# A change to a kernel

A Trainium2 kernel in raw Bass. Each change is traced through the code before it is run; then its result is given, and at the end why.

## The inputs

From the reference program:

~~~python
kernel_name = 'mk_flamingo_gated_d4_seqx_r4_1551c4'
~~~

The reference program's inputs, by name, type and shape:

~~~text
x: float32 [2, 1024, 256]
ctx_1024: float32 [2, 77, 256]
mask_BxS2_bf1: bool [2, 77]
g_xattn: float32 [4]
g_ffn: float32 [4]
L0_xattn_fm_w: float32 [16, 16]
L0_xattn_fm_b: float32 [16]
L0_xattn_fc_w: float32 [256, 512]
L0_xattn_fc_b: float32 [256]
L0_ffn_wg_red: float32 [16, 256]
L0_ffn_wg: float32 [8, 16]
L0_ffn_w1: float32 [8, 256, 1024]
L0_ffn_b1: float32 [8, 1024]
L0_ffn_w2: float32 [8, 1024, 256]
L0_ffn_b2: float32 [8, 256]
L1_xattn_W_lin: float32 [512, 256]
L1_xattn_b_lin: float32 [256]
L1_xattn_W_gate: float32 [512, 256]
L1_xattn_b_gate: float32 [256]
L1_ffn_gate_w: float32 [8, 256]
L1_ffn_w_gate: float32 [8, 256, 352]
L1_ffn_w_up: float32 [8, 256, 352]
L1_ffn_w_down: float32 [8, 352, 256]
L1_ffn_sw_gate: float32 [256, 352]
L1_ffn_sw_up: float32 [256, 352]
L1_ffn_sw_down: float32 [352, 256]
L1_ffn_shared_gate_w: float32 [1, 256]
L2_xattn_WQ: float32 [16, 256, 64]
L2_xattn_WK: float32 [16, 256, 64]
L2_xattn_WV: float32 [16, 256, 64]
L2_xattn_WO: float32 [1024, 256]
L2_ffn_w1: float32 [1024, 256]
L2_ffn_conv_w: float32 [1024, 1, 3]
L2_ffn_conv_b: float32 [1024]
L2_ffn_w2: float32 [256, 1024]
L3_xattn_g_x: float32 [256]
L3_xattn_b_x: float32 [256]
L3_xattn_g_l: float32 [256]
L3_xattn_b_l: float32 [256]
L3_xattn_Wq: float32 [256, 1024]
L3_xattn_Wkv: float32 [256, 2048]
L3_xattn_Wout: float32 [1024, 256]
L3_xattn_g_o: float32 [256]
L3_xattn_b_o: float32 [256]
L3_ffn_cn_w1: float32 [256, 256]
L3_ffn_cn_b1: float32 [256]
L3_ffn_cn_w2: float32 [256, 128]
L3_ffn_cn_b2: float32 [128]
L3_ffn_cn_w3: float32 [128, 64]
L3_ffn_cn_b3: float32 [64]
L3_ffn_cn_w4: float32 [64, 1]
L3_ffn_cn_b4: float32 [1]
L3_ffn_gc_w1: float32 [256, 128]
L3_ffn_gc_b1: float32 [128]
L3_ffn_gc_w2: float32 [128, 64]
L3_ffn_gc_b2: float32 [64]
L3_ffn_gc_w3: float32 [64, 1]
L3_ffn_gc_b3: float32 [1]
L3_ffn_adaptive_range: float32 [1]
~~~

## The kernel

This version passes the check below. Parts that the changes do not touch are left out, as marked.

~~~python
from contextlib import ExitStack
import numpy as np
import concourse.bass as bass
from concourse import mybir
F32 = mybir.dt.float32
BF16 = mybir.dt.bfloat16
U8 = mybir.dt.uint8
U32 = mybir.dt.uint32
ALU = mybir.AluOpType
ACT = mybir.ActivationFunctionType
AX = mybir.AxisListType
P = 128
B, S, D = 2, 1024, 256
T = B * S
NT = T // P
NB = T // 512
KD = D // P
C = 77
# ... lines 19 to 28 left out
TS = 256
# ... lines 30 to 32 left out
DH = 64
KV = C + S
NKT = -(-KV // P)
KL = KV - (NKT - 1) * P
MAGIC = float(3 * 2 ** 22)
NEG = -1.0e30
EPS_LN = 1e-5
ALL_STAGES = (0, 1, 2, 3, 4, 5, 6, 7)
def build(nc, A, out, stages=ALL_STAGES):
    ctx = ExitStack()
    with ctx:
        def sb(name, shape, dt=F32):
            return ctx.enter_context(nc.sbuf_tensor(name, shape, dt))
        def sem(name):
            return ctx.enter_context(nc.semaphore(name))
        X = sb("x_res", [P, NT, D])
        XN = sb("xn_tok", [P, NT, D])
        XNT = sb("xn_feat", [P, KD, T])
        CT = sb("ctx_feat", [P, KD, B * C])
        CX = sb("ctx_tok", [C, B, D])
        ident = sb("ident", [P, P])
        identb = sb("identb", [P, P], BF16)
        ones = sb("ones", [P, P])
        gates = sb("gates", [P, 8])
        tg = sb("tg", [P, 8])
        sgn = sb("sgn", [P, 4])
        lnst = sb("lnst", [P, NT, 6])
        lnmv = sb("lnmv", [P, NT, 2])
# ... lines 61 to 71 stand in the diff
            words = n if dt == F32 else n // 2
            v = region[0:rows, at:at + words]
            if dt != F32:
                v = v.bitcast(dt)
            if len(shape) == 2:
                v = v.rearrange("p (a b) -> p a b", a=shape[0])
            if len(shape) == 3:
                v = v.rearrange("p (a b c) -> p a b c", a=shape[0], b=shape[1])
            return v
# ... lines 81 to 162 left out
        xnf = XN[:, :, :].rearrange("p a b -> p (a b)")
        s5_q1f = [cut(AR, 4096 + D * i, D) for i in range(2)]
        s5_q1 = cut(AR, 4608, 2, D, dt=BF16)
        s5_hp = [cut(xnf, 1028 * i, S + 2) for i in range(2)]
        s5_cw = cut(small, 256, HID2 // P, 4)
        s5_n = cut(small, 288, 16)
# ... lines 169 to 191 stand in the diff
        s7_w4 = cut(WO, 832, 1, rows=64)
        s7_w4b = cut(WO, 840, P, rows=64)
        s7_g1 = cut(WO, 1000, KD, P)
        s7_g2 = cut(WO, 1256, 64)
# ... lines 196 to 213 left out
        const_in = sem("const_in")
        stage_end = sem("stage_end")
# ... lines 216 to 229 stand in the diff
        dn_mm, dn_add = sem("dn_mm"), sem("dn_add")
        op0_sb, gv_sb = sem("op0_sb"), sem("gv_sb")
# ... lines 232 to 241 left out
        t5_tr, t5_q, t5_q2, t5_tr2, t5_q2t, t5_o, t5_add = (
            sem("t5_tr"), sem("t5_q"), sem("t5_q2"), sem("t5_tr2"), sem("t5_q2t"), sem("t5_o"), sem("t5_add"))
# ... lines 244 to 250 stand in the diff
        n7_mm, n7_act, n7_dve = sem("n7_mm"), sem("n7_act"), sem("n7_dve")
# ... lines 252 to 265 left out
        def meet(eng, s):
            eng.drain().then_inc(stage_end, 1)
            eng.wait_ge(stage_end, 4 * ends[s])
        ln_no = {}
# ... lines 270 to 276 stand in the diff
                xn_no[ln_no[s] + j] = m
# ... lines 278 to 282 left out
        at_no = {s: i for i, s in enumerate(x for x in stages if x in (0, 4))}
# ... lines 284 to 291 stand in the diff
            def ld(dst, src, s):
                sp.dma_start(dst, src).then_inc(s, 16)
            for b in range(4):
                ld(X[:, 4 * b:4 * b + 4, :], A["x"].rearrange("(t p) d -> p t d", p=P)[:, 4 * b:4 * b + 4, :], const_in)
# ... lines 296 to 301 left out
            def before(s):
                i = stages.index(s)
                if i >= 2:
                    sp.wait_ge(stage_end, 4 * (i - 1))
            def now(s):
                i = stages.index(s)
                if i >= 1:
                    sp.wait_ge(stage_end, 4 * i)
            def vo_trip(s):
# ... lines 311 to 313 left out
                for u in range(4):
                    b, half = u // 2, u % 2
                    sp.wait_ge(vo_sb, B * H * a + 8 * (u + 1))
# ... lines 317 to 358 left out
            for s in stages:
# ... lines 360 to 396 left out
                elif s == 5:
                    ld(s5_w1, A["s5_w1t"].rearrange("(k p) n -> p k n", p=P), w_in[5])
# ... lines 399 to 414 stand in the diff
                                     (s7_w3, A["s7_w3"]), (s7_w4, A["s7_w4"]),
# ... lines 416 to 418 left out
            sp.wait_ge(stage_end, 4 * len(stages))
            for b in range(4):
                sp.dma_start(out.rearrange("(t p) d -> p t d", p=P)[:, 4 * b:4 * b + 4, :], X[:, 4 * b:4 * b + 4, :]).then_inc(out_done, 16)
            sp.wait_ge(out_done, 64)
        @block.tensor
        def _(pe):
            def mm(o, lhsT, rhs, start=True, stop=True, **kw):
                return pe.matmul(o, lhsT, rhs, start=start, stop=stop, **kw)
            def layer_norm(n, tr):
                for g in range(4):
                    pe.wait_ge(ln_xn, NT * xn_no[n] + 4 * g + 4)
# ... lines 430 to 538 left out
            def expert_tiles(st):
                n_up = HID0 // P if st == 1 else 3
                wts = s1_w if st == 1 else s3_w
                def turn(i):
# ... lines 543 to 545 left out
                    for k in range(KD):
                        for j in range(SUB):
                            c0 = k * TS + j * P
# ... lines 549 to 551 left out
                for i in range(SLOTS[st] + 1):
                    if i < SLOTS[st]:
# ... lines 554 to 556 left out
                        for m in range(n_up):
# ... lines 558 to 563 left out
                            else:
                                rows = I1C[m]
                                for half in range(2):
                                    for k in range(KD):
                                        c0 = half * I1 + m * P
# ... lines 569 to 614 left out
            def stage3():
# ... lines 616 to 626 left out
                for i in range(NB + 1):
                    if i < NB:
# ... lines 629 to 631 left out
                        for m, rows in enumerate(I1C):
# ... lines 633 to 635 left out
                            for half in range(2):
                                for k in range(KD):
                                    c0 = half * I1 + m * P
# ... lines 639 to 654 left out
            def stage2():
# ... lines 656 to 675 left out
                for t in range(NT):
# ... lines 677 to 679 left out
                    for k in range(4):
                        src = XNT if k < 2 else s2_wct
                        last = mm(PS[:, 6 + t % 2, :], src[:, k % 2, t * P:(t + 1) * P], s2_w[:, k], start=(k == 0), stop=(k == 3))
                    last.then_inc(x2_mm, 1)
            def stage5():
                pe.wait_ge(q5_n, 1)
                mm(PS[:, 0, 0:2], ones[:, :], s5_n[:, 0:2]).then_inc(q5_s, 1)
                for t in range(NT):
# ... lines 688 to 690 left out
                    bank = PS[:, 1 + t % 3, :].bitcast(BF16)
# ... lines 692 to 697 left out
                for b in range(B):
                    for m in range(8):
# ... lines 700 to 705 left out
                        for half in range(2):
                            for k in range(KD):
                                c0 = b * S + half * 512
# ... lines 709 to 713 left out
                    for i in range(10):
# ... lines 715 to 721 left out
                        if 1 <= i <= 8:
# ... lines 723 to 726 left out
                            bank = PS[:, u % 2, :].bitcast(BF16)
# ... lines 728 to 738 left out
            def stage6():
                layer_norm(ln_no[6] + 1, tr_no[6])
                pe.wait_ge(cn6_x, 1)
                for k in range(KD):
                    for b in range(B):
# ... lines 744 to 820 stand in the diff
                pe.wait_ge(m7, 1)
# ... lines 822 to 871 left out
        def _(act):
            chain = [0]
            def link(ins):
                chain[0] += 1
                ins.then_inc(act_chain, 1)
                act.wait_ge(act_chain, chain[0])
# ... lines 878 to 985 left out
            def stage5():
                layer_norm(ln_no[5])
                for t in range(NT):
                    act.wait_ge(q5_tr, t + 1)
                    act.activation(s5_qt[:, :, t * P:(t + 1) * P], PS[:, 1 + t % 3, :].bitcast(BF16)[:, 0:D].rearrange("p (k n) -> p k n", k=KD), ACT.Copy).then_inc(q5_t, 1)
                    if t % 4 == 3:
                        g = t // 4
                        act.activation(s5_srow[:, g * 512:(g + 1) * 512], PS[:, 4 + g, :], ACT.Copy).then_inc(q5_r, 1)
                for b in range(B):
                    for m in range(9):
                        n = 8 * b + m
                        if m < 8:
# ... lines 998 to 1000 left out
                            act.activation(s5_y[:, m], s5_hp[n % 2][:, 1:S + 1], ACT.Identity, bias=s5_cw[:, m, 3:4], scale=s5_cw[:, m, 1:2]).then_inc(h5_y0, 1)
# ... lines 1002 to 1004 left out
                    for i in range(9):
                        t = 8 * b + i
                        if i < 8:
# ... lines 1008 to 1010 left out
                            act.activation(s5_q2[:, t % 2], s5_q2f[t % 2], ACT.Copy, bias=-MAGIC).then_inc(t5_q2, 1)
                        if i >= 1:
                            u = t - 1
                            act.wait_ge(t5_tr2, u + 1)
                            if u >= 2:
# ... lines 1016 to 1022 stand in the diff
                act.wait_ge(ln_var, n0 + 3)
                act.activation(lnsd[0:C, 0:B], lnve[0:C, 0:B], ACT.Sqrt).then_inc(ln_std, 1)
                act.wait_ge(cn6_tr, 1)
                for k in range(KD):
                    last = act.activation(s6_cnt[:, k], PS[:, k, 0:B * C], ACT.Identity, bias=s6_gb[:, 1, k:k + 1], scale=s6_gb[:, 0, k:k + 1])
# ... lines 1028 to 1068 stand in the diff
                act.wait_ge(gc7_mm, 1)
                act.activation(s7_gh1, PS[:, 0, 0:B], ACT.Gelu, bias=s7_b[:, 4:5]).then_inc(gc7, 1)
                act.wait_ge(gc7_mm, 2)
                act.activation(s7_gh2[0:64], PS[0:64, 1, 0:B], ACT.Gelu, bias=s7_b[0:64, 5:6]).then_inc(gc7, 1)
                act.wait_ge(gc7_mm, 3)
                act.activation(s7_gf, PS[:, 2, 0:B], ACT.Sigmoid, bias=s7_b[:, 7:8]).then_inc(gc7, 1)
# ... lines 1075 to 1102 left out
        def _(pool):
# ... lines 1104 to 1108 left out
            for st in zeroed:
                n = SLOTS[st] * SUB
                pool.dma_start(xs_dram[st].rearrange("(p a) d -> p a d", p=P), zero[:, :].unsqueeze(1).broadcast_to([P, n, D])).then_inc(zero_out, 16)
            def expert_tiles(st):
# ... lines 1113 to 1124 left out
                for t in range(NT):
                    for j in range(top):
                        dst = XN[:, t, :] if j == 0 else s3_y2[:, t]
                        pool.indirect_dma_start(dst, None, ys_dram[st], bass.IndirectOffsetOnAxis(ap=pos_i[:, j, t:t + 1], axis=0))\
                            .then_inc(per["yg_in", st], 16)
# ... lines 1130 to 1135 stand in the diff
            chain = [0]
            def link(ins):
                chain[0] += 1
                ins.then_inc(dve_chain, 1)
                dve.wait_ge(dve_chain, chain[0])
            def layer_norm(n, tr=None, src=X, gb=None):
# ... lines 1142 to 1147 left out
                dve.tensor_scalar(lnve[:, :], lnmv[:, :, 1], EPS_LN, None, ALU.add).then_inc(ln_var, 1)
                dve.wait_ge(ln_std, n + 1)
                link(dve.reciprocal(lnrs[:, :], lnsd[:, :]))
                for t in range(NT):
                    dve.tensor_scalar(XN[:, t, :], src[:, t, :], lnmv[:, t, 0:1], lnrs[:, t:t + 1], ALU.subtract, ALU.mult).then_inc(ln_xn, 1)
                if tr is None:
                    dve.wait_ge(ln_xn, NT * (xn_no[n] + 1))
# ... lines 1155 to 1412 left out
            def stage5():
# ... lines 1414 to 1443 left out
                for b in range(B):
                    for m in range(9):
                        n = 8 * b + m
                        if m < 8:
# ... lines 1448 to 1450 left out
                            dve.tensor_tensor(s5_hp[n % 2][:, 1:S + 1], PS[:, 2 * (n % 2):2 * (n % 2) + 2, :].rearrange("p a n -> p (a n)"),
                                              s5_srow[:, b * S:(b + 1) * S], ALU.mult).then_inc(h5_hp, 1)
                        if m >= 1:
# ... lines 1454 to 1457 left out
                            dve.scalar_tensor_tensor(out=y, in0=s5_hp[u % 2][:, 2:S + 2], scalar=s5_cw[:, m - 1, 2:3], in1=y, op0=ALU.mult, op1=ALU.add).then_inc(h5_y1, 1)
                    for i in range(10):
# ... lines 1460 to 1473 left out
                        if i >= 2:
                            u = t - 2
                            link(dve.tensor_scalar(s5_o2[:, u:u + 1], s5_o2[:, u:u + 1], tg[:, 6:7], None, ALU.mult))
                            dve.wait_ge(t5_o, u + 1)
# ... lines 1478 to 1484 stand in the diff
                for b in range(B):
                    last = dve.bn_stats(lnst[0:C, b, :], CX[:, b, :])
# ... lines 1487 to 1490 left out
                dve.tensor_scalar(lnve[0:C, 0:B], lnmv[0:C, 0:B, 1], EPS_LN, None, ALU.add).then_inc(ln_var, 1)
                link(dve.tensor_copy(s6_mbf, s6_mb))
                link(dve.tensor_scalar(s6_mbf, s6_mbf, -1.0, -NEG, ALU.add, ALU.mult))
                dve.wait_ge(ln_std, n0 + 3)
                link(dve.reciprocal(lnrs[0:C, 0:B], lnsd[0:C, 0:B]))
# ... lines 1496 to 1563 stand in the diff
                dve.wait_ge(ln_fv, 4 * (tr_no[7] + 1))
                dve.wait_ge(w_in[7], 16 * 8)
                link(dve.tensor_reduce(s7_mean, XNT[:, :, :].rearrange("p k (b n) -> p k b n", b=B), AX.X, ALU.add))
                dve.tensor_scalar(s7_g3b, ones[0:64, :], s7_g3, None, ALU.mult)
                dve.tensor_scalar(s7_w4b, ones[0:64, :], s7_w4, None, ALU.mult)
                dve.tensor_scalar(s7_mean, s7_mean, 1.0 / S, None, ALU.mult).then_inc(m7, 1)
# ... lines 1570 to 1586 left out
                for t in range(NT):
                    dve.wait_ge(f7_tr, t + 1)
                    dve.scalar_tensor_tensor(out=X[:, t, :], in0=PS[:, t % 8, 0:D], scalar=tg[:, 7:8], in1=X[:, t, :], op0=ALU.mult, op1=ALU.add).then_inc(f7_add, 1)
            todo = {0: stage0, 1: stage1, 2: stage2, 3: stage3, 4: stage4, 5: stage5, 6: stage6, 7: stage7}
# ... lines 1591 to 1596 stand in the diff
def layouts(i):
# ... lines 1598 to 1678 left out
~~~

## The check

Each version is built for the chip and then run in the instruction-level simulator with its race detector on. The run must end, and the outputs must be finite and agree with the reference within bounds. A version can fail by a data race, a semaphore race, a deadlock, NaN or inf, wrong values, a read of memory that it has not written, or a refusal by the build. The simulator fills memory that was never written with NaN and refuses most reads of bytes that still belong to an earlier tile.

## Change 1, to the kernel above

~~~diff
--- before.py
+++ after.py
@@ -61,11 +61,13 @@
         lnve = sb("lnve", [P, NT])
         lnsd = sb("lnsd", [P, NT])
         lnrs = sb("lnrs", [P, NT])
-        WE = sb("w_even", [P, 10240])
+        WE = sb("w_even", [P, 9216])
         WO = sb("w_odd", [P, 8192])
         AR = sb("arena", [P, 16384])
         small = sb("small", [P, 640])
         zero = sb("zero_row", [P, D])
+        onesb = sb("onesb", [P, P], BF16)
+        OT = sb("out_feat", [P, 4, S])
         PS = ctx.enter_context(nc.psum_tensor("ps", [P, 8, 512], F32))
         def cut(region, at, *shape, rows=P, dt=F32):
             n = int(np.prod(shape))
@@ -169,23 +171,31 @@
         s5_am, s5_sc, s5_is = cut(small, 304, NT), cut(small, 320, NT), cut(small, 336, NT)
         s5_m2, s5_c2, s5_o2 = cut(small, 352, NT), cut(small, 368, NT), cut(small, 384, NT)
         s6_wout = cut(WE, 0, 8, D)
-        s6_wc = [[cut(WE, 2048 + 768 * i + 256 * j, KD, P) for j in range(3)] for i in range(2)]
-        s6_q = [cut(AR, 3280 * i, S) for i in range(2)]
-        s6_k = [cut(AR, 3280 * i + 1024, 1104) for i in range(2)]
-        s6_v = [cut(AR, 3280 * i + 2128, NKT, P) for i in range(2)]
-        s6_p = [cut(AR, 6560 + 1104 * i, 1104) for i in range(2)]
-        s6_pt = [cut(AR, 8768 + 1152 * i, NKT, P) for i in range(2)]
-        s6_o = [cut(AR, 11072 + 128 * i, P) for i in range(2)]
-        s6_ot = [cut(AR, 11328 + 128 * i, P) for i in range(2)]
-        s6_cn = cut(AR, 11584, B, D, rows=C)
-        s6_cnt = cut(AR, 12096, KD, B * C)
-        s6_mb = AR[0:1, 12416:12416 + 40].bitcast(U8)[:, 0:B * C]
-        s6_mbf = cut(AR, 12480, B * C, rows=1)
-        s6_out = XN
+        s6_wq, s6_wk, s6_wv = (cut(WE, 2048 * (i + 1), KD, 8 * P) for i in range(3))
+        s6_gob = cut(WE, 8192, 2, D)
+        s6_kx = [cut(WE, 8704 + 154 * i, 2, C) for i in range(2)]
+        s6_mkb = cut(WE, 9012, B, 2 * C, dt=BF16)
+        s6_p = [[cut(WO, 1536 + 1104 * (2 * i + h), 1104) for h in range(2)] for i in range(2)]
+        s6_q = [cut(WO, 5952 + 1024 * i, S) for i in range(2)]
+        s6_pt = [[cut(AR, 4608 * i + 2304 * h, NKT, 2 * P) for h in range(2)] for i in range(2)]
+        s6_k = [cut(AR, 9216 + 1024 * i, S) for i in range(2)]
+        s6_v = [cut(AR, 11264 + 1152 * i, NKT, P) for i in range(2)]
+        s6_r = [cut(AR, 13568 + 256 * i, 2 * P) for i in range(2)]
+        s6_rb = [cut(AR, 14080 + 256 * i, 4, DH) for i in range(2)]
+        s6_z = [cut(AR, 14592 + 512 * i, 2, D) for i in range(2)]
+        s6_cnt = cut(AR, 15616, KD, B * C)
+        s6_mb = AR[0:1, 15924:15924 + 40].bitcast(U8)[:, 0:B * C]
+        s6_mbf = cut(AR, 15968, B * C, rows=1)
+        s6_cn = cut(AR, 0, B, D, rows=C)
+        s6_ot = [cut(xnf, S * c, S) for c in range(4)] + [OT[:, c, :] for c in range(4)]
         s6_gb = cut(small, 400, 4, KD)
-        s6_gob = cut(WE, 3600, 2, D)
-        s6_mx, s6_sm, s6_rc = cut(small, 420, 2), cut(small, 424, 4), cut(small, 434, 2)
-        s6_sc = PS[:, 0:3, :].rearrange("p a n -> p (a n)")[:, 0:KV]
+        s6_cm, s6_nm = cut(small, 420, 2, 2), cut(small, 424, 2, 2)
+        s6_sm, s6_rc = cut(small, 428, 2, 4), cut(small, 436, 2, 4)
+        psf = PS[:, :, :].rearrange("p a n -> p (a n)")
+        s6_sc = [psf[:, 0:KV], psf[:, 5 * 512 - KV:5 * 512]]
+        s6_main = [psf[:, 0:S], psf[:, 3 * 512:3 * 512 + S]]
+        at2 = PS[:, 2, 0:C]
+        s6_both = bass.AP(tensor=at2.tensor, offset=at2.offset, ap=[at2.ap[0], [512 - C, 2], [1, C]])
         s7_w1 = cut(WO, 0, KD, D)
         s7_w2 = cut(WO, 512, KD, P)
         s7_w3 = cut(WO, 768, 64)
@@ -216,14 +226,14 @@
         memset_done = sem("memset_done")
         dve_chain = sem("dve_chain")
         act_chain = sem("act_chain")
-        wa_in = {s: sem(f"wa{s}_in") for s in (1, 3, 6)}
+        wa_in = {s: sem(f"wa{s}_in") for s in (1, 3)}
         w_in = [sem(f"w{s}_in") for s in range(8)]
         ln_var, ln_std, ln_xn = sem("ln_var"), sem("ln_std"), sem("ln_xn")
         ln_tr, ln_fa, ln_fv = sem("ln_tr"), sem("ln_fa"), sem("ln_fv")
         prep_mm, prep_sb = sem("prep_mm"), sem("prep_sb")
         vo_mm, vo_sb, vo_in = sem("vo_mm"), sem("vo_sb"), sem("vo_in")
         vo_out = [sem(f"vo_out{u}") for u in range(4)]
-        we_in = {(s, i): sem(f"we{s}_{i}_in") for s, i in ((3, 1), (6, 0), (6, 1))}
+        we_in = {(s, i): sem(f"we{s}_{i}_in") for s, i in ((3, 1),)}
         at_s, at_sub, at_exp, at_p = sem("at_s"), sem("at_sub"), sem("at_exp"), sem("at_p")
         at_tr, at_pta, at_ptv, at_o, at_add = (sem("at_tr"), sem("at_pta"), sem("at_ptv"), sem("at_o"), sem("at_add"))
         gt_mm, gt_sb = sem("gt_mm"), sem("gt_sb")
@@ -244,7 +254,8 @@
         c6_mm, c6_sb = sem("c6_mm"), sem("c6_sb")
         a6_s, a6_mx, a6_p, a6_tr, a6_o, a6_on = (
             sem("a6_s"), sem("a6_mx"), sem("a6_p"), sem("a6_tr"), sem("a6_o"), sem("a6_on"))
-        o6_tr, o6_t, o6_mm, o6_add = sem("o6_tr"), sem("o6_t"), sem("o6_mm"), sem("o6_add")
+        a6_rb, o6_mm, o6_z, o6_sd = sem("a6_rb"), sem("o6_mm"), sem("o6_z"), sem("o6_sd")
+        z6_in, m6_sb, g6_sb, x6_b = sem("z6_in"), sem("m6_sb"), sem("g6_sb"), sem("x6_b")
         q5_n, q5_s, q5_w, q5_r = sem("q5_n"), sem("q5_s"), sem("q5_w"), sem("q5_r")
         cn6_x, cn6_tr, cn6_f, a6_pta, a6_ptv = sem("cn6_x"), sem("cn6_tr"), sem("cn6_f"), sem("a6_pta"), sem("a6_ptv")
         m7, gc7_mm, gc7, f7_tr, f7_add = sem("m7"), sem("gc7_mm"), sem("gc7"), sem("f7_tr"), sem("f7_add")
@@ -270,7 +281,7 @@
         n = 0
         for s in stages:
             ln_no[s] = n
-            n += 1 if s != 6 else 4
+            n += 1 if s != 6 else 3
         xn_no, m = {}, 0
         for s in stages:
             for j in range(2 if s == 6 else 1):
@@ -284,8 +295,17 @@
         gt_no = {s: i for i, s in enumerate(x for x in stages if x in (1, 3))}
         up_base = {1: 0, 3: E0 * NB if 1 in stages else 0}
         dn_base = {1: 0, 3: NT if 1 in stages else 0}
-        def c6_done(g):
-            return 8 + min(g // 2, 120)
+        NU = 128
+        t6_no, t6_sb, done = {}, {}, {"act": 0, "dve": 0}
+        for u in range(NU + 2):
+            batch = [(4, u - 2)] if u >= 2 else []
+            batch += [(i, u - 1) for i in range(4)] if 1 <= u <= NU else []
+            batch += [("r", (u - 2) // 2)] if u % 2 == 0 and u >= 2 else []
+            for key in batch:
+                eng = "dve" if key[0] in (2, 3) else "act"
+                done[eng] += 1
+                t6_no[key] = len(t6_no)
+                t6_sb[t6_no[key]] = (eng, done[eng])
         block = ctx.enter_context(nc.Block())
         @block.sync
         def _(sp):
@@ -399,16 +419,13 @@
                     ld(s5_w2, A["s5_w2t"].rearrange("(m p) d -> p m d", p=P), w_in[5])
                     ld(s5_cw, A["s5_cw"], w_in[5])
                 elif s == 6:
+                    ld(s6_gb, A["s6_gb"], w_in[6])
+                    ld(s6_mb, A["mask"], w_in[6])
+                    ld(s6_gob, A["s6_gob"].partition_broadcast(P), w_in[6])
+                    ld(s6_wq, A["s6_wq"].rearrange("(k p) n -> p k n", p=P), w_in[6])
+                    ld(s6_wk, A["s6_wk"].rearrange("(k p) n -> p k n", p=P), w_in[6])
+                    ld(s6_wv, A["s6_wv"].rearrange("(k p) n -> p k n", p=P), w_in[6])
                     ld(s6_wout, A["s6_wout"].rearrange("(c p) d -> p c d", p=P), w_in[6])
-                    ld(s6_gb, A["s6_gb"], w_in[6])
-                    ld(s6_gob, A["s6_gob"].partition_broadcast(P), w_in[6])
-                    now(6)
-                    ld(s6_mb, A["mask"], w_in[6])
-                    for c in range(8):
-                        if c >= 2:
-                            sp.wait_ge(c6_mm, 16 * (c - 1))
-                        for j in range(3):
-                            ld(s6_wc[c % 2][j], A[("s6_wq", "s6_wk", "s6_wv")[j]].rearrange("(k p) n -> p k n", p=P)[:, :, c * P:(c + 1) * P], we_in[6, c % 2])
                 elif s == 7:
                     for dst, src in ((s7_w1, A["s7_w1"].rearrange("(k p) n -> p k n", p=P)),
                                      (s7_w2, A["s7_w2"].rearrange("(k p) n -> p k n", p=P)),
@@ -744,77 +761,121 @@
                         last = pe.transpose(PS[:, k, b * C:(b + 1) * C], s6_cn[:, b, k * P:(k + 1) * P], ident[0:C, 0:C])
                 last.then_inc(cn6_tr, 1)
                 pe.wait_ge(cn6_f, 1)
-                pe.wait_ge(w_in[6], 16 * 4)
-                def piece(n, j):
-                    c, b = divmod(n, 2)
-                    wq, wk, wv = s6_wc[c % 2]
-                    if b == 0 and j == 0:
-                        pe.wait_ge(we_in[6, c % 2], 48 * (c // 2 + 1))
-                    pe.wait_ge(c6_sb, 8 * n + j) if n or j else None
-                    if j < 5:
-                        w = wq if j < 2 else wk
+                pe.wait_ge(w_in[6], 16 * 7)
+                def piece(n, j, bank):
+                    b, c = divmod(n, 8)
+                    if j < 4:
+                        w = s6_wq if j < 2 else s6_wk
                         for k in range(KD):
-                            rhs = s6_cnt[:, k, b * C:(b + 1) * C] if j == 4 else XNT[:, k, b * S + (j % 2) * 512:b * S + (j % 2) * 512 + 512]
-                            last = mm(PS[:, 7, 0:C if j == 4 else 512], w[:, k], rhs, start=(k == 0), stop=(k == 1))
-                    else:
-                        for i in range(4 * (j - 5), min(4 * (j - 5) + 4, NKT)):
+                            c0 = b * S + (j % 2) * 512
+                            last = mm(PS[:, bank, :], w[:, k, c * P:(c + 1) * P], XNT[:, k, c0:c0 + 512], start=(k == 0), stop=(k == 1))
+                    elif j < 7:
+                        for i in range(4 * (j - 4), min(4 * (j - 4) + 4, NKT)):
                             for k in range(KD):
                                 lhs = XNT[:, k, b * S + i * P:b * S + (i + 1) * P] if i < 8 else s6_cnt[:, k, b * C:(b + 1) * C]
                                 rows = P if i < 8 else C
-                                last = mm(PS[0:rows, 7, (i % 4) * P:(i % 4 + 1) * P], lhs, wv[:, k], start=(k == 0), stop=(k == 1))
+                                last = mm(PS[0:rows, bank, (i % 4) * P:(i % 4 + 1) * P], lhs, s6_wv[:, k, c * P:(c + 1) * P],
+                                          start=(k == 0), stop=(k == 1))
+                    else:
+                        for k in range(KD):
+                            last = mm(PS[:, bank, 0:C], s6_wk[:, k, c * P:(c + 1) * P], s6_cnt[:, k, b * C:(b + 1) * C], start=(k == 0), stop=(k == 1))
                     last.then_inc(c6_mm, 1)
+                def scores(u):
+                    n, qt = divmod(u, 8)
+                    b = n // 8
+                    if qt == 0:
+                        pe.wait_ge(c6_sb, 8 * (n + 1))
+                    if u == 0:
+                        pe.wait_ge(m6_sb, 1)
+                    else:
+                        pe.wait_ge(a6_p, 2 * u)
+                    q0 = qt * P
+                    mm(s6_both, s6_q[n % 2][:, q0:q0 + P], s6_kx[n % 2], stop=False)
+                    mm(s6_both, onesb[:, :], s6_mkb[:, b].rearrange("p (h c) -> p h c", h=2), start=False).then_inc(a6_s, 1)
+                    for i in range(2):
+                        for h in range(2):
+                            r = 64 * h
+                            last = mm(PS[:, 3 * h + i, :], s6_q[n % 2][r:r + 64, q0:q0 + P], s6_k[n % 2][r:r + 64, i * 512:(i + 1) * 512])
+                    last.then_inc(a6_s, 1)
+                def bank_free(key):
+                    t = t6_no[key]
+                    if t >= 2:
+                        eng, count = t6_sb[t - 2]
+                        pe.wait_ge(a6_pta if eng == "act" else a6_ptv, count)
+                    return 5 + t % 2
+                def p_turn(u, i):
+                    pe.wait_ge(a6_p, 2 * u + (1 if i < 2 else 2))
+                    bank = bank_free((i, u))
+                    src = s6_p[u % 2][i // 2]
+                    for j in range(4):
+                        c0 = (i % 2) * 512 + j * P + (C if i >= 2 else 0)
+                        last = pe.transpose(PS[:, bank, j * P:(j + 1) * P], src[:, c0:c0 + P], ident[:, :])
+                    last.then_inc(a6_tr, 1)
+                def ctx_turn(u):
+                    bank = bank_free((4, u))
+                    pe.transpose(PS[0:C, bank, 0:P], s6_p[u % 2][0][:, S:KV], ident[:, :])
+                    pe.transpose(PS[0:C, bank, P:2 * P], s6_p[u % 2][1][:, 0:C], ident[:, :]).then_inc(a6_tr, 1)
+                def sums_turn(g):
+                    pe.wait_ge(a6_rb, g + 1)
+                    bank = bank_free(("r", g))
+                    for i in range(2):
+                        last = pe.transpose(PS[:, bank, i * P:(i + 1) * P], s6_rb[g % 2][:, 2 * i:2 * i + 2].rearrange("p h d -> p (h d)"), ident[:, :])
+                    last.then_inc(a6_tr, 1)
+                def weigh(g):
+                    n = g // 4
+                    pe.wait_ge(a6_pta, t6_sb[t6_no[4, 2 * g + 1]][1])
+                    pe.wait_ge(a6_ptv, t6_sb[t6_no[3, 2 * g + 1]][1])
+                    pe.wait_ge(c6_sb, 8 + min(2 * (g + 2), 8 * 15))
+                    if g >= 1:
+                        pe.wait_ge(a6_on, g)
+                    if (g - 1) % 32 >= 28 and g >= 1:
+                        pe.wait_ge(o6_z, 4 * ((g - 1) // 32) + (g - 1) % 32 - 27)
+                    for i in range(NKT):
+                        rows = P if i < NKT - 1 else C
+                        for h in range(2):
+                            r = 64 * h
+                            last = mm(PS[r:r + 64, 7, 0:2 * P], s6_v[n % 2][0:rows, i, r:r + 64], s6_pt[g % 2][h][0:rows, i], start=(i == 0), stop=(i == NKT - 1))
+                    last.then_inc(a6_o, 1)
+                def project(g):
+                    pe.wait_ge(a6_on, g + 1)
+                    pe.wait_ge(c6_sb, 8 + min(2 * (g + 2), 8 * 15))
+                    for i in range(2):
+                        q0 = 2 * P * (g % 4) + i * P
+                        for c in range(8):
+                            last = mm(PS[:, 7, i * D:(i + 1) * D], s6_ot[c][:, q0:q0 + P], s6_wout[:, c], start=(c == 0), stop=(c == 7))
+                    last.then_inc(o6_mm, 1)
                 for j in range(8):
-                    piece(0, j)
-                NU = 16
-                G = 16 * NU
-                for g in range(G + 4):
-                    if g < G:
-                        n, q, hh = g // 16, (g % 16) // 2, g % 2
-                        b, r = n % 2, 64 * (g % 2)
-                        if g % 16 == 0:
-                            pe.wait_ge(c6_sb, 8 * (n + 1))
-                        if g >= 1:
-                            pe.wait_ge(a6_p, g)
-                        for i, (c0, w) in enumerate(((0, 512), (512, 512), (1024, C))):
-                            last = mm(PS[:, i, 0:w], s6_q[n % 2][r:r + 64, q * P:(q + 1) * P], s6_k[n % 2][r:r + 64, c0:c0 + w], stop=(i < 2))
-                        last = mm(PS[:, 2, 0:C], ones[0:1, :], s6_mbf[:, b * C:(b + 1) * C], start=False)
-                        last.then_inc(a6_s, 1)
-                    if g % 2 == 0 and g >= 4:
-                        k = (g - 4) // 2
-                        pe.wait_ge(a6_on, k + 1)
-                        if c6_done(g):
-                            pe.wait_ge(c6_sb, c6_done(g))
-                        pe.transpose(PS[:, 7, 0:P], s6_o[k % 2], ident[:, :]).then_inc(o6_tr, 1)
-                    if g % 2 == 1 and g >= 5:
-                        k = (g - 5) // 2
-                        pe.wait_ge(o6_t, k + 1)
-                        mm(PS[:, 6, D:2 * D], s6_ot[k % 2], s6_wout[:, k // 16]).then_inc(o6_mm, 1)
-                    if g % 2 == 1 and g < G - 16:
-                        piece(g // 16 + 1, (g % 16) // 2)
-                    if 1 <= g <= G:
-                        u = g - 1
-                        pe.wait_ge(a6_p, u + 1)
-                        if u >= 1:
-                            pe.wait_ge(a6_pta, u)
-                            pe.wait_ge(a6_ptv, u)
-                        for i in range(NKT):
-                            rows = P if i < NKT - 1 else KL
-                            last = pe.transpose(PS[0:rows, 3 + i // 4, (i % 4) * P:(i % 4 + 1) * P], s6_p[u % 2][:, i * P:i * P + rows], ident[:, :])
-                        last.then_inc(a6_tr, 1)
-                    if 2 <= g <= G + 1:
-                        u = g - 2
-                        n, hh = u // 16, u % 2
-                        pe.wait_ge(a6_pta, u + 1)
-                        pe.wait_ge(a6_ptv, u + 1)
-                        if hh == 0 and u >= 2:
-                            pe.wait_ge(a6_on, u // 2)
-                        if hh == 1 and u >= 3:
-                            pe.wait_ge(o6_add, (u - 3) // 2 + 1)
-                        for i in range(NKT):
-                            rows = P if i < NKT - 1 else KL
-                            last = mm(PS[:, 6, 64 * hh:64 * hh + 64], s6_pt[u % 2][0:rows, i], s6_v[n % 2][0:rows, i, 64 * hh:64 * hh + 64],
-                                      start=(i == 0), stop=(i == NKT - 1))
-                        last.then_inc(a6_o, 1)
+                    piece(0, j, j)
+                for u in range(NU + 5):
+                    even = u % 2 == 0
+                    n, j = u // 8 + 1, u % 8
+                    if u < NU:
+                        scores(u)
+                    if 2 <= u < NU + 2:
+                        ctx_turn(u - 2)
+                    if 1 <= u <= NU:
+                        p_turn(u - 1, 0)
+                        p_turn(u - 1, 1)
+                    if even and n < 16:
+                        if u >= 4:
+                            pe.wait_ge(a6_on, u // 2 - 1)
+                        pe.wait_ge(c6_sb, 8 * n + j)
+                        if (u // 2 - 3) % 32 >= 28 and u >= 6:
+                            pe.wait_ge(o6_z, 4 * ((u // 2 - 3) // 32) + (u // 2 - 3) % 32 - 27)
+                        piece(n, j, 7)
+                    if not even and 3 <= u < NU + 3:
+                        weigh((u - 3) // 2)
+                    if 1 <= u <= NU:
+                        p_turn(u - 1, 2)
+                        p_turn(u - 1, 3)
+                    if even:
+                        if n < 16:
+                            pe.wait_ge(c6_sb, 8 * n + j + 1)
+                            piece(n, j + 1, 7)
+                        if 2 <= u <= NU:
+                            sums_turn((u - 2) // 2)
+                        if u >= 4 and (u // 2 - 2) % 32 >= 28:
+                            project(u // 2 - 2)
             def stage7():
                 layer_norm(ln_no[7], tr_no[7])
                 pe.wait_ge(w_in[7], 16 * 8)
@@ -1016,7 +1077,7 @@
                                 act.wait_ge(t5_o, u - 1)
                             act.activation(s5_q2t[:, u % 2], PS[:, u % 2, :].bitcast(BF16), ACT.Copy).then_inc(t5_q2t, 1)
             def stage6():
-                act.wait_ge(w_in[6], 16 * 4)
+                act.wait_ge(w_in[6], 16 * 7)
                 n0 = ln_no[6]
                 layer_norm(n0)
                 layer_norm(n0 + 1, tr_no[6], s6_gb)
@@ -1028,41 +1089,61 @@
                 last.then_inc(cn6_f, 1)
                 def piece(n, j):
                     act.wait_ge(c6_mm, 8 * n + j + 1)
-                    if j < 2:
-                        last = act.activation(s6_q[n % 2][:, j * 512:(j + 1) * 512], PS[:, 7, :], ACT.Copy, scale=DH ** -0.5)
-                    elif j < 4:
-                        last = act.activation(s6_k[n % 2][:, (j - 2) * 512:(j - 1) * 512], PS[:, 7, :], ACT.Copy)
+                    bank = j if n == 0 else 7
+                    if j == 1:
+                        last = act.activation(s6_q[n % 2][:, 512:S], PS[:, bank, :], ACT.Copy, scale=DH ** -0.5)
+                    elif j == 3:
+                        last = act.activation(s6_k[n % 2][:, 512:S], PS[:, bank, :], ACT.Copy)
+                    elif j == 5:
+                        last = act.activation(s6_v[n % 2][:, 4:8].rearrange("p a n -> p (a n)"), PS[:, bank, :], ACT.Copy)
                     else:
-                        last = act.activation(s6_k[n % 2][:, S:KV], PS[:, 7, 0:C], ACT.Copy)
+                        if n < 2:
+                            act.wait_ge(z6_in, 2)
+                        act.activation(s6_kx[n % 2][0:64, 0], PS[0:64, bank, 0:C], ACT.Copy)
+                        last = act.activation(s6_kx[n % 2][64:P, 1], PS[64:P, bank, 0:C], ACT.Copy)
                     last.then_inc(c6_sb, 1)
-                for j in range(5):
+                def turned(key):
+                    t = t6_no[key]
+                    act.wait_ge(a6_tr, t + 1)
+                    return 5 + t % 2
+                for j in range(1, 8, 2):
                     piece(0, j)
-                G = 256
-                for g in range(G + 4):
-                    if g < G:
-                        act.wait_ge(a6_mx, g + 1)
-                        if g >= 2:
-                            act.wait_ge(a6_tr, g - 1)
-                        if g >= 4 and g % 2 == 0:
-                            act.wait_ge(a6_on, (g - 4) // 2 + 1)
-                        act.activation(s6_p[g % 2][:, 0:KV], s6_sc, ACT.Exp, bias=s6_mx[:, g % 2:g % 2 + 1],
-                                       accum_out=s6_sm[:, g % 4:g % 4 + 1]).then_inc(a6_p, 1)
-                    if g % 2 == 0 and g >= 4:
-                        k = (g - 4) // 2
-                        act.wait_ge(o6_tr, k + 1)
-                        if k >= 2:
-                            act.wait_ge(o6_mm, k - 1)
-                        act.activation(s6_ot[k % 2], PS[:, 7, 0:P], ACT.Copy).then_inc(o6_t, 1)
-                    if g % 2 == 1 and g < G - 16 and (g % 16) // 2 < 5:
-                        piece(g // 16 + 1, (g % 16) // 2)
-                    if 1 <= g <= G:
-                        u = g - 1
-                        act.wait_ge(a6_tr, u + 1)
-                        if u >= 2:
-                            act.wait_ge(a6_o, u - 1)
-                        act.activation(s6_pt[u % 2][:, 0:4].rearrange("p a n -> p (a n)"), PS[:, 3, :], ACT.Copy).then_inc(a6_pta, 1)
-                act.wait_ge(ln_var, n0 + 4)
-                act.activation(lnsd[:, :], lnve[:, :], ACT.Sqrt).then_inc(ln_std, 1)
+                for u in range(NU + 5):
+                    even = u % 2 == 0
+                    n, j = u // 8 + 1, u % 8
+                    if 2 <= u < NU + 2:
+                        v = u - 2
+                        g, c0 = v // 2, (v % 2) * P
+                        bank = turned((4, v))
+                        for h in range(2):
+                            last = act.activation(s6_pt[g % 2][h][0:C, 8, c0:c0 + P], PS[0:C, bank, h * P:(h + 1) * P], ACT.Copy)
+                        last.then_inc(a6_pta, 1)
+                    if 1 <= u <= NU:
+                        v = u - 1
+                        g, c0 = v // 2, (v % 2) * P
+                        for i in range(2):
+                            bank = turned((i, v))
+                            if g >= 2:
+                                act.wait_ge(a6_o, g - 1)
+                            act.activation(s6_pt[g % 2][0][:, 4 * i:4 * i + 4, c0:c0 + P], PS[:, bank, :].rearrange("p (a n) -> p a n", a=4), ACT.Copy).then_inc(a6_pta, 1)
+                    if u < NU:
+                        g = u // 2
+                        for h in range(2):
+                            act.wait_ge(a6_mx, 2 * u + h + 1)
+                            act.activation(s6_p[u % 2][h][:, 0:KV], s6_sc[h], ACT.Exp, bias=s6_nm[:, u % 2, h:h + 1],
+                                           accum_out=s6_sm[:, g % 2, 2 * (u % 2) + h:2 * (u % 2) + h + 1]).then_inc(a6_p, 1)
+                    if even:
+                        if n < 16:
+                            piece(n, j + 1)
+                        if 2 <= u <= NU:
+                            g = (u - 2) // 2
+                            bank = turned(("r", g))
+                            act.activation(s6_r[g % 2], PS[:, bank, 0:2 * P], ACT.Copy).then_inc(a6_pta, 1)
+                        if u >= 4 and (u // 2 - 2) % 32 >= 28:
+                            g = u // 2 - 2
+                            t = 8 * (g // 32) + 2 * (g % 4)
+                            act.wait_ge(o6_z, 4 * (g // 32) + g % 32 - 27)
+                            act.activation(lnsd[:, t:t + 2], lnve[:, t:t + 2], ACT.Sqrt).then_inc(o6_sd, 1)
             def stage7():
                 layer_norm(ln_no[7], tr_no[7])
                 act.wait_ge(w_in[7], 16 * 8)
@@ -1130,6 +1211,12 @@
             for s in stages:
                 if s in (1, 3):
                     expert_tiles(s)
+                if s == 6:
+                    pool.memset(WE[:, 8704:9012], 0.0).then_inc(z6_in, 1)
+                    pool.memset(s6_mkb, 0.0).then_inc(z6_in, 1)
+                    pool.wait_ge(g6_sb, 1)
+                    pool.wait_ge(ln_xn, NT * (xn_no[ln_no[6]] + 1))
+                    pool.tensor_tensor(X[:, :, :], X[:, :, :], s6_gob[:, 1].unsqueeze(1).broadcast_to([P, NT, D]), ALU.add).then_inc(x6_b, 1)
                 meet(pool, s)
         @block.vector
         def _(dve):
@@ -1478,7 +1565,7 @@
                             dve.scalar_tensor_tensor(out=X[:, u, :], in0=PS[:, 2 + u % 2, 0:D], scalar=s5_o2[:, u:u + 1], in1=X[:, u, :],
                                                      op0=ALU.mult, op1=ALU.add).then_inc(t5_add, 1)
             def stage6():
-                dve.wait_ge(w_in[6], 16 * 4)
+                dve.wait_ge(w_in[6], 16 * 7)
                 n0 = ln_no[6]
                 layer_norm(n0)
                 layer_norm(n0 + 1, tr_no[6], XN, s6_gb)
@@ -1496,68 +1583,88 @@
                 for b in range(B):
                     last = dve.tensor_scalar(s6_cn[:, b], CX[:, b, :], lnmv[0:C, b, 0:1], lnrs[0:C, b:b + 1], ALU.subtract, ALU.mult)
                 last.then_inc(cn6_x, 1)
+                dve.wait_ge(z6_in, 2)
+                for h in range(2):
+                    last = dve.tensor_copy(s6_mkb[0:1].rearrange("p b (h c) -> p b h c", h=2)[:, :, h], s6_mbf.rearrange("p (b c) -> p b c", b=B))
+                last.then_inc(m6_sb, 1)
+                dve.tensor_scalar(s6_gob, s6_gob, tg[:, 3:4], None, ALU.mult).then_inc(g6_sb, 1)
                 def piece(n, j):
                     dve.wait_ge(c6_mm, 8 * n + j + 1)
-                    i0 = 4 * (j - 5)
-                    if j < 7:
-                        last = dve.tensor_copy(s6_v[n % 2][:, i0:i0 + 4].rearrange("p a n -> p (a n)"), PS[:, 7, :])
+                    bank = j if n == 0 else 7
+                    if j == 0:
+                        last = dve.tensor_scalar(s6_q[n % 2][:, 0:512], PS[:, bank, :], DH ** -0.5, None, ALU.mult)
+                    elif j == 2:
+                        last = dve.tensor_copy(s6_k[n % 2][:, 0:512], PS[:, bank, :])
+                    elif j == 4:
+                        last = dve.tensor_copy(s6_v[n % 2][:, 0:4].rearrange("p a n -> p (a n)"), PS[:, bank, :])
                     else:
-                        last = dve.tensor_copy(s6_v[n % 2][0:C, 8], PS[0:C, 7, 0:P])
+                        last = dve.tensor_copy(s6_v[n % 2][0:C, 8], PS[0:C, bank, 0:P])
                     last.then_inc(c6_sb, 1)
-                for j in range(5, 8):
+                def normed(g):
+                    t = 8 * (g // 32) + 2 * (g % 4)
+                    dve.wait_ge(o6_mm, 4 * (g // 32) + g % 32 - 27)
+                    for i in range(2):
+                        last = dve.bn_stats(lnst[:, t + i, :], PS[:, 7, i * D:(i + 1) * D])
+                    link(last)
+                    for i in range(2):
+                        last = dve.bn_aggr(lnmv[:, t + i, :], lnst[:, t + i, :])
+                    link(last)
+                    dve.tensor_scalar(lnve[:, t:t + 2], lnmv[:, t:t + 2, 1], EPS_LN, None, ALU.add)
+                    for i in range(2):
+                        last = dve.scalar_tensor_tensor(out=s6_z[g % 2][:, i], in0=PS[:, 7, i * D:(i + 1) * D], scalar=lnmv[:, t + i, 0:1],
+                                                        in1=s6_gob[:, 0], op0=ALU.subtract, op1=ALU.mult)
+                    last.then_inc(o6_z, 1)
+                def added(g):
+                    t = 8 * (g // 32) + 2 * (g % 4)
+                    no = 4 * (g // 32) + g % 32 - 27
+                    dve.wait_ge(x6_b, 1)
+                    dve.wait_ge(o6_sd, no)
+                    link(dve.reciprocal(lnrs[:, t:t + 2], lnsd[:, t:t + 2]))
+                    for i in range(2):
+                        dve.scalar_tensor_tensor(out=X[:, t + i, :], in0=s6_z[g % 2][:, i], scalar=lnrs[:, t + i:t + i + 1], in1=X[:, t + i, :],
+                                                 op0=ALU.mult, op1=ALU.add)
+                for j in range(0, 8, 2):
                     piece(0, j)
-                G = 256
-                for g in range(G + 4):
-                    if g < G:
-                        dve.wait_ge(a6_s, g + 1)
+                for u in range(NU + 6):
+                    even = u % 2 == 0
+                    n, j = u // 8 + 1, u % 8
+                    if even and 2 <= u <= NU:
+                        g = (u - 2) // 2
+                        dve.wait_ge(a6_p, 4 * g + 4)
+                        link(dve.reciprocal(s6_rc[:, g % 2], s6_sm[:, g % 2]))
                         if g >= 2:
-                            dve.wait_ge(a6_p, g - 1)
-                        dve.tensor_reduce(s6_mx[:, g % 2:g % 2 + 1], s6_sc, AX.X, ALU.max, negate=True).then_inc(a6_mx, 1)
-                    if g % 2 == 1 and g >= 5:
-                        k = (g - 5) // 2
-                        n = k // 8
-                        c, t = n // 2, 8 * (n % 2) + k % 8
-                        dve.wait_ge(o6_mm, k + 1)
-                        if c == 0:
-                            last = dve.tensor_copy(s6_out[:, t, :], PS[:, 6, D:2 * D])
-                        else:
-                            last = dve.tensor_tensor(s6_out[:, t, :], PS[:, 6, D:2 * D], s6_out[:, t, :], ALU.add)
-                        last.then_inc(o6_add, 1)
-                    if g % 2 == 1 and g < G - 16 and (g % 16) // 2 >= 5:
-                        piece(g // 16 + 1, (g % 16) // 2)
-                    if 1 <= g <= G:
-                        u = g - 1
-                        dve.wait_ge(a6_tr, u + 1)
-                        if u >= 2:
-                            dve.wait_ge(a6_o, u - 1)
-                        dve.tensor_copy(s6_pt[u % 2][:, 4:8].rearrange("p a n -> p (a n)"), PS[:, 4, :])
-                        dve.tensor_copy(s6_pt[u % 2][0:KL, 8], PS[0:KL, 5, 0:P]).then_inc(a6_ptv, 1)
-                    if g % 2 == 1 and 3 <= g <= G + 1:
-                        k = (g - 3) // 2
-                        dve.wait_ge(a6_o, 2 * k + 2)
-                        link(dve.reciprocal(s6_rc, s6_sm[:, 2 * (k % 2):2 * (k % 2) + 2]))
-                        if k >= 2:
-                            dve.wait_ge(o6_tr, k - 1)
-                        for hh in range(2):
-                            last = dve.tensor_scalar(s6_o[k % 2][:, 64 * hh:64 * hh + 64], PS[:, 6, 64 * hh:64 * hh + 64], s6_rc[:, hh:hh + 1], None, ALU.mult)
-                        last.then_inc(a6_on, 1)
-                dve.wait_ge(o6_add, G // 2)
-                for t in range(NT):
-                    last = dve.bn_stats(lnst[:, t, :], s6_out[:, t, :])
-                link(last)
-                for t in range(NT):
-                    last = dve.bn_aggr(lnmv[:, t, :], lnst[:, t, :])
-                link(last)
-                dve.tensor_scalar(lnve[:, :], lnmv[:, :, 1], EPS_LN, None, ALU.add).then_inc(ln_var, 1)
-                link(dve.tensor_scalar(s6_gob, s6_gob, tg[:, 3:4], None, ALU.mult))
-                dve.wait_ge(ln_std, n0 + 4)
-                link(dve.reciprocal(lnrs[:, :], lnsd[:, :]))
-                for t in range(NT):
-                    last = dve.tensor_scalar(s6_out[:, t, :], s6_out[:, t, :], lnmv[:, t, 0:1], lnrs[:, t:t + 1], ALU.subtract, ALU.mult)
-                link(last)
-                link(dve.tensor_tensor(s6_out[:, :, :], s6_out[:, :, :], s6_gob[:, 0].unsqueeze(1).broadcast_to([P, NT, D]), ALU.mult))
-                link(dve.tensor_tensor(s6_out[:, :, :], s6_out[:, :, :], s6_gob[:, 1].unsqueeze(1).broadcast_to([P, NT, D]), ALU.add))
-                link(dve.tensor_tensor(X[:, :, :], X[:, :, :], s6_out[:, :, :], ALU.add))
+                            dve.wait_ge(a6_tr, t6_no["r", g - 2] + 1)
+                        dve.tensor_copy(s6_rb[g % 2], s6_rc[:, g % 2].unsqueeze(2).broadcast_to([P, 4, DH])).then_inc(a6_rb, 1)
+                    if u < NU:
+                        dve.wait_ge(a6_s, 2 * u + 1)
+                        dve.tensor_reduce(s6_cm[:, u % 2], s6_both, AX.X, ALU.max, negate=True)
+                        dve.wait_ge(a6_s, 2 * u + 2)
+                        for h in range(2):
+                            m = s6_nm[:, u % 2, h:h + 1]
+                            link(dve.tensor_reduce(m, s6_main[h], AX.X, ALU.max, negate=True))
+                            dve.tensor_tensor(m, m, s6_cm[:, u % 2, h:h + 1], ALU.min).then_inc(a6_mx, 1)
+                    if even and n < 16:
+                        piece(n, j)
+                    if not even and 3 <= u < NU + 3:
+                        g = (u - 3) // 2
+                        bw, c = g // 32, (g // 4) % 8
+                        q0 = 2 * P * (g % 4)
+                        dve.wait_ge(a6_o, g + 1)
+                        dve.wait_ge(a6_pta, t6_sb[t6_no["r", g]][1])
+                        dve.tensor_tensor(s6_ot[c][:, q0:q0 + 2 * P], PS[:, 7, 0:2 * P], s6_r[g % 2], ALU.mult).then_inc(a6_on, 1)
+                    if 1 <= u <= NU:
+                        v = u - 1
+                        g, c0 = v // 2, (v % 2) * P
+                        for i in (2, 3):
+                            t = t6_no[i, v]
+                            dve.wait_ge(a6_tr, t + 1)
+                            if g >= 2:
+                                dve.wait_ge(a6_o, g - 1)
+                            dve.tensor_copy(s6_pt[g % 2][1][:, 4 * (i - 2):4 * (i - 2) + 4, c0:c0 + P], PS[:, 5 + t % 2, :].rearrange("p (a n) -> p a n", a=4)).then_inc(a6_ptv, 1)
+                    if even and u >= 4 and (u // 2 - 2) % 32 >= 28:
+                        normed(u // 2 - 2)
+                    if not even and u >= 5 and ((u - 1) // 2 - 2) % 32 >= 28:
+                        added((u - 1) // 2 - 2)
             def stage7():
                 layer_norm(ln_no[7], tr_no[7])
                 dve.wait_ge(ln_fa, 4 * (tr_no[7] + 1))
@@ -1591,6 +1698,7 @@
             dve.wait_ge(const_in, 16 * 10)
             dve.wait_ge(tanh_done, 1)
             dve.tensor_copy(identb[:, :], ident[:, :])
+            dve.tensor_copy(onesb[:, :], ones[:, :])
             for s in stages:
                 todo[s]()
                 meet(dve, s)
~~~

### Trace

1. Hunks, in order.
- WE shrinks to 9216 words. `onesb` and `OT` are added.
- Stage 6 views are rebuilt: q and p in WO, k, v, pt, r, rb, z in AR, ot in XN and OT. PSUM views are `s6_sc`, `s6_main`, `s6_both`.
- Semaphores: `wa6`, `we6`, `o6_tr`, `o6_t` and `o6_add` go; `a6_rb`, `o6_z`, `o6_sd`, `z6_in`, `m6_sb`, `g6_sb`, `x6_b` come. Stage 6 takes 3 norm numbers.
- The `t6_no`/`t6_sb` tables alternate turns over banks 5 and 6.
- SP makes seven loads, with no `now(6)`.
- The PE, ACT and DVE loops now work on head pairs, with bank 7 shared by `piece`, `weigh` and `project`. Pool clears `kx` and `mkb` and adds the bias into X.
- DVE fills `onesb` at the start.

2. Space, in bytes per partition.
X, XN, XNT 49152; CT 1232; CX 2048; ident, identb, ones 1280; gates, tg, sgn 80; lnst, lnmv 512; lnve, lnsd, lnrs 192; WE 36864; WO 32768; AR 65536; small 2560; zero 1024; onesb 256; OT 16384. The sum is 209888. The Trainium skill's SBUF page gives about 208 KiB usable, so the printed tensors fit with about 2,900 left. WE ends at 9012+154=9166, WO at 5952+2048=8000, AR at 15968+154=16122. Whether an omitted WE view passes 9216 is not shown.

3. Loads. The seven `ld(..., w_in[6])` calls give 112, and all three engines wait for 16*7. `s6_mb` at AR 15924 now loads during stage 5. Does stage 5 use those words? The views of `s5_y` and `s5_q2t` are left out, so this stays an unmeasured risk.

4. `s6_both`. The base is bank 2 column 0, and the step 512-77=435 puts the second block at columns 435..511. `s6_sc[1]` starts at 2560-1101=1459=1024+435, which matches. `s6_kx` slot 0 holds rows 0..63, slot 1 rows 64..127, and the remainder is zeroed by Pool; ACT waits `z6_in` 2 before writing. The bf16 matmul takes all 128 rows of `onesb` and `mkb`; DVE writes row 0 after `z6_in` 2 and PE waits `m6_sb`. The group opens with `stop=False` and continues with `start=False` in the same bank, with no other start in between. The operands are legal and written.

5. Initial pieces use banks 0..7. Are the norm's evacuations over? PE waits `cn6_x`, which DVE raises after its layer norm, and `cn6_f`, which ACT raises after its own. Both readers are behind those increments.

6. Scores. At u, PE waits `a6_p` 2u, so both exps of u-1 have left banks 0..4. DVE reads `s6_both` after 2u+1 and the main banks after 2u+2. ACT's first exp reads banks 0..2 while DVE reduces banks 3 and 4, so no bank is shared. For u=2, exp rewrites `s6_p[0]`; ACT has already waited for turn (4,0), the last transpose to read it.

7. Turns. u=1 gives t 0..3 for (0..3,0). u=2 gives (4,0)=4, (0..3,1)=5..8, r0=9. PE issues them in that order, and `bank_free` waits for turn t-2. For r0 that is turn 7, key (2,1), counted on DVE. `s6_pt` reuse at g=2 waits `a6_o` 1. These counts agree.

8. Bank 7, `weigh(g)` at u=2g+3. Which pieces precede it? Those at even u from 0 to 2g+2, which is g+2 pairs. The wait `8 + min(2 * (g + 2), 8 * 15)` counts all of them. `a6_on` g covers the previous weigh, and `o6_z` covers project(g-1). `piece` at even u≥4 waits `a6_on` u/2-1 for the weigh of u-1. Both are closed.

9. Bank 7, `project(g)` at u=2g+4. The same formula `8 + min(2 * (g + 2), 8 * 15)` is used, but one more pair has been issued by now. At the first use, g=28, u=60: n=60//8+1=8 and j=4. PE runs `piece(8,4,7)` (index 68), waits `c6_sb` 69, and runs `piece(8,5,7)` (index 69). Its evacuation by ACT raises `c6_sb` to 70. Project waits for 8+60=68, already met by the wait for 69.

10. Does something else order ACT's copy of piece 69 before project? Between them stands `sums_turn(29)`. It waits `a6_rb` 30, raised by DVE at the top of its trip 60. It also waits for `t6_sb` of key (2,59), a DVE copy. Project then waits `a6_on` 29, a DVE increment from trip 59. None comes from ACT after its copy. The ACT waits in `p_turn(59,2)` and `p_turn(59,3)` concern the exps of trip 59 and turns (0,59) and (1,59), which ACT does before the exps of trip 60, while `piece(n, j + 1)` comes after those exps. DVE reaches the key (2,59) copy without waiting for ACT's exps of trip 60.

11. So ACT's `act.activation(s6_v[n % 2][:, 4:8]..., PS[:, bank, :], ACT.Copy)` with bank 7 and project's `mm(PS[:, 7, i * D:(i + 1) * D], ...)` are unordered. They touch the same 512 columns, read against write. The PSUM page also calls two engines in one bank and quadrant at once a collision. The same gap recurs at u=62, 64 and 66. At g=60..63, n is 16 or 17 and no pieces remain, so only the first batch is exposed.

12. Remaining places. `s6_ot[0]` is rewritten for g=32 after `a6_o` 33, behind project(31) in PE order. X: Pool adds after `ln_xn` of the first norm, and `added` waits `x6_b`. `s6_sm` is rewritten only after an `a6_mx` that follows the reciprocal. `lnve` is written before `o6_z`, and ACT waits that. DVE's `normed` at u=60 waits for project at u=60, which depends on nothing later, so no cycle appears.

13. Weighing. The arithmetic, layouts and buffer rotation hold. The project wait falls two counts short, and no other edge from ACT replaces it. An ordering checker should see it on any schedule, before any comparison of values. The forecast is a data race on PSUM bank 7 between ACT's read of the piece and PE's project write; the early mask load, if it overlaps stage 5 data, would fall in the same class.

Verdict before the run: it fails with a data race (chance of passing: 7 in 100).

### Result

The version failed with a data race.

~~~text
PsumBankConflict: PSUM bank conflict (core 0): Activation READ(ps) and the earlier PE WRITE(ps) both use PSUM bank 7, partitions 0-31, and nothing orders them: the earlier instruction is PE instruction #5283 and engine Activation is only synchronized with PE instructions through #5272.
Prior Instruction I-8385 :  PE Matmult out=[dt.float32@ps_set+3840:[[4096, 128], [1, 256]]] in=[dt.float32@w_even_set:[[9216, 128], [1, 256]], dt.float32@xn_tok_set+128:[[4096, 128], [1, 128]]] start_tensor_calc=True stop_tensor_calc=False tile_size=(128, 128) tile_position=(0, 0) 
Current Instruction I-14430 : ACT Activation wait:S[c6_mm]>=70 out=[dt.float32@arena_set+11776:[[16384, 128], [1, 512]]] in=[dt.float32@ps_set+3584:[[4096, 128], [1, 512]], 0, 1, 0] func=ActivationFunctionType.Copy  update:S[c6_sb]++1
~~~

## Trying a fix

Steps 9 to 11 found it: the write at 3840 is the second half of `project(28)`, PE #5283. The ACT copy waiting for c6_mm 70 evacuates piece 69. `project` needs `2 * (g + 3)`, hence c6_sb 70 instead of 68; `weigh` already counts correctly.

~~~diff
--- before.py
+++ after.py
@@ -839,5 +839,5 @@
                 def project(g):
                     pe.wait_ge(a6_on, g + 1)
-                    pe.wait_ge(c6_sb, 8 + min(2 * (g + 2), 8 * 15))
+                    pe.wait_ge(c6_sb, 8 + min(2 * (g + 3), 8 * 15))
                     for i in range(2):
                         q0 = 2 * P * (g % 4) + i * P
~~~

The waits become 70, 72, 74 and 76 for g=28..31, and stay 128 for g=60..63, so every earlier piece has left bank 7. ACT copies piece 69 before its wait for o6_z, so no cycle forms, and space is unchanged. The unrun tail of `normed` and `added` could hide another fault, but its printed counts agree. Chance of passing: 88 in 100.

The patched version passed the check.

The run confirms the forecast: with 70, 72, 74 and 76 at g=28..31 the race is gone, no cycle forms, and the tail of `normed` and `added` brought up no other fault; the patched version was not run on a chip. The patch cures the fault and gives up the unordered overlap of ACT's copy with the projection.

## Why change 1 failed

The rule is in the message and in the Trainium skill's PSUM page: two engines must not touch one bank and quadrant at once. Before the change the projection wrote bank 6, and the transpose that shared bank 7 with the pieces waited for `c6_done(g)`, 8 + min(g // 2, 120), exactly the pieces issued by then. A chip would be exposed to `PSUM_COLLISION`, or to a value block overwritten before it is copied; not run.

The trace in hindsight. The trace's forecast was right. Step 9 decided it, with the count of 68 against 70, and step 10 excluded every other edge from ACT. Steps 9 to 11 hold on a recount: turn (2,59) is two before r29, the gap repeats at u=62, 64 and 66, and no piece is left at u=124, where the second batch of projections begins. Steps 2 and 3 left doubts on omitted lines: a WE view past 9216 words, and the early mask load over stage 5 data. The patched version keeps both arrangements and passes the simulator, so neither is a fault for this check, and step 13's second candidate, the mask load, is not reported.

To carry over. When two consumers of one shared PSUM bank sit at different places in a pipelined loop and reuse one wait formula, count for each the evacuations issued before it, at its own trip, and look for an edge from the engine that does the last one.
